# A change to a kernel

A Trainium2 kernel in raw Bass. Each change is traced through the code before it is run; then its result is given, and at the end why.

## The inputs

From the reference program:

~~~python
kernel_name = 'mk_seq_preln_d1_jaxref_r4_45c061'
~~~

The reference program's inputs, by name, type and shape:

~~~text
L0_attn_x: float32 [4, 512, 512]
L0_attn_Wq: float32 [512, 512]
L0_attn_Wk: float32 [512, 512]
L0_attn_Wv: float32 [512, 512]
L0_attn_Wo: float32 [512, 512]
L0_attn_Wg1: float32 [512, 32]
L0_attn_Wg2: float32 [32, 512]
L0_attn_norm_weight: float32 [512]
L0_ffn_gate_W_packed: int32 [4096, 256]
L0_ffn_gate_scales: float32 [4096, 16]
L0_ffn_up_W_packed: int32 [4096, 256]
L0_ffn_up_scales: float32 [4096, 16]
L0_ffn_down_W_packed: int32 [512, 2048]
L0_ffn_down_scales: float32 [512, 128]
~~~

## The kernel

This version passes the check below. Parts that the changes do not touch are left out, as marked.

~~~python
from contextlib import ExitStack
import numpy as np
import concourse.bass as bass
from concourse import mybir
from concourse.alu_op_type import AluOpType as ALU
ACT = mybir.ActivationFunctionType
F32 = mybir.dt.float32
F32R = mybir.dt.float32r
F16 = mybir.dt.float16
I32 = mybir.dt.int32
P = 128
BATCH, SEQ, EMBED = 4, 512, 512
HEADS, HD = 16, 32
MLP = 4096
KT = EMBED // P
# ... lines 16 to 55 left out
def build(nc, x, wq, wk, wv, wo, wg1, wg2, norm_w, packed, scales,
          rot, mask, decay_q, decay_k, lam_c, half, ident, out):
    ctx = ExitStack()
    with ctx:
        def sb(name, shape, dt=F32, scope=ctx):
            return scope.enter_context(nc.sbuf_tensor(name, shape, dt))
        def sem(name):
            return ctx.enter_context(nc.semaphore(name))
        acc = sb("acc", [P, TILES, EMBED])
        idt = sb("idt", [P, P])
        ws = sb("ws", [P, 2, OPS, P])
        stg = sb("stg", [P, 2 * OPS * P])
        pk = stg[:, 0:512].bitcast(I32)
        sc = stg[:, 512:1024]
        nib = stg[:, 1024:1536].bitcast(I32)
        ln1 = sb("ln1", [P, TILES, 2])
        ln2 = sb("ln2", [P, TILES, 2])
        r1 = sb("r1", [P, TILES])
        nm1 = sb("nm1", [P, TILES])
        r2 = sb("r2", [P, TILES])
        nm2 = sb("nm2", [P, TILES])
        nt_v = sb("nt_v", [P, 16])
        nt_t = sb("nt_t", [P, 16])
        bst1 = sb("bst1", [P, TILES, 6])
        with ExitStack() as early:
            w_in = sb("w_in", [P, 3, KT * 512], F32, early)
        wgh = sb("wgh", [P, 2, OPS, P], F32R)
        wgl = sb("wgl", [P, 2, OPS, P], F32R)
        wuh = sb("wuh", [P, 2, OPS, P], F32R)
        wul = sb("wul", [P, 2, OPS, P], F32R)
        wdh = sb("wdh", [P, 2, 512], F32R)
# ... lines 87 to 102 stand in the diff
            g4 = sb("g4", [P, P], F32R, att)
            g4h = sb("g4h", [P, P], F32R, att)
            rotT = sb("rotT", [P, 2, CHUNKS, HD], F32, att)
            qr = sb("qr", [P, 2, 512], F32, att)
            dqT = sb("dqT", [P, KT, P], F32, att)
            qT = sb("qT", [P, KT, P], F32, att)
            kT = sb("kT", [P, KT, P], F32, att)
            maskT = sb("maskT", [P, QB, 512], F32, att)
            vs = sb("vs", [P, 2, 512], F32, att)
# ... lines 112 to 124 stand in the diff
        hh = [sb(f"hh{n}", [P, 512], F32R) for n in range(4)]
        hl = [sb(f"hl{n}", [P, 512], F32R) for n in range(4)]
        cxa = sb("cxa", [P, 512])
        cxb = sb("cxb", [P, 512])
        xoh1 = sb("xoh1", [P, OPS, 2, 512], F32R)
        xol1 = sb("xol1", [P, OPS, 2, 512], F32R)
        with ExitStack() as att_w:
            w_hi = [sb(f"w_hi{n}", [P, KT, 512], F32R, att_w) for n in range(3)]
            w_lo = [sb(f"w_lo{n}", [P, KT, 512], F32R, att_w) for n in range(3)]
            xst = sb("xst", [P, 2 * OPS * P], F32, att_w)
        xoh0 = sb("xoh0", [P, OPS, 2, 512], F32R)
        xol0 = sb("xol0", [P, OPS, 2, 512], F32R)
        xoh, xol = [xoh0, xoh1], [xol0, xol1]
        w_hi.append(wo_h)
        w_lo.append(wo_l)
        x_stage = [xst[:]] + 4 * [ws[:].rearrange("p a s m -> p (a s m)"), stg[:]]
        def x1_group(k):
            return X1_ORDER[k // 4], 2 * (k % 4), min(2, OPS - 2 * (k % 4)), x_stage[k // 4]
        bank = [ctx.enter_context(nc.psum_tensor(f"bank{n}", [P, 512], F32)) for n in range(8)]
        BQ, BK, BS, BV, BO = bank[0], bank[1], bank[2:6], bank[6], bank[7]
        GA, GB, GC = bank[0], bank[1], bank[6]
# ... lines 146 to 148 left out
        BX = [bank[n] for n in X1_BANKS]
        s_x = [sem(f"s_x{b}") for b in range(BATCH)]
        s_xt0 = sem("s_xt0")
        s_nw = sem("s_nw")
        s_id = sem("s_id")
        s_w = [[sem(f"s_w{n}{h}") for h in "ab"] for n in range(4)]
        s_g1 = sem("s_g1")
        s_g2 = sem("s_g2")
        s_rot = sem("s_rot")
        s_tab = sem("s_tab")
        s_pk, s_sc = sem("s_pk"), sem("s_sc")
        s_out = sem("s_out")
        s_whi = sem("s_whi")
        s_wlo = sem("s_wlo")
        s_ghi = sem("s_ghi")
        s_glo = sem("s_glo")
        s_bn1 = sem("s_bn1")
        s_ln1 = sem("s_ln1")
        s_nt = sem("s_nt")
        s_ntl = sem("s_ntl")
        s_r1 = sem("s_r1")
        s_r2 = sem("s_r2")
        s_st0 = sem("s_st0")
# ... lines 172 to 177 stand in the diff
        rope_a, rope_b, rope_c = sem("rope_a"), sem("rope_b"), sem("rope_c")
        kd_done = sem("kd_done")
        qkt_ps, qt_sb, kt_sb, qd_sb = sem("qkt_ps"), sem("qt_sb"), sem("kt_sb"), sem("qd_sb")
        score_ps, prob_sb = sem("score_ps"), sem("prob_sb")
        inter_ps, o_ps, kv_ps = sem("inter_ps"), sem("o_ps"), sem("kv_ps")
        oT_sb, ob_ps = sem("oT_sb"), sem("ob_ps")
        st_scaled, st_done = sem("st_scaled"), sem("st_done")
        xg_done, sq_done, ms_done, on_done = (sem("xg_done"), sem("sq_done"), sem("ms_done"),
                                              sem("on_done"))
        ot_ps, ot_hi, ot_lo, wo_ps = sem("ot_ps"), sem("ot_hi"), sem("ot_lo"), sem("wo_ps")
        x1_done = sem("x1_done")
        bst_done, ln2_done = sem("bst_done"), sem("ln2_done")
        dq_bits, dq_f, dq_hi, dq_lo = sem("dq_bits"), sem("dq_f"), sem("dq_hi"), sem("dq_lo")
        s_sum = sem("s_sum")
        xs_done = sem("xs_done")
        x1t_ps, x1t_hi, x1t_lo = sem("x1t_ps"), sem("x1t_hi"), sem("x1t_lo")
        g_ps, g_copy, g_sum = sem("g_ps"), sem("g_copy"), sem("g_sum")
        u_ps, u_copy, u_sum = sem("u_ps"), sem("u_copy"), sem("u_sum")
        h_gelu = [sem(f"h_gelu{n}") for n in range(4)]
        h_prod = [sem(f"h_prod{n}") for n in range(4)]
        h_hi = [sem(f"h_hi{n}") for n in range(4)]
# ... lines 199 to 206 left out
        def near_end(b, c, ahead):
            return isinstance(b, int) and b * CHUNKS + c + ahead >= TILES
        def at_start(b, c):
            return isinstance(b, int) and b == 0 and c == 0
        def wait(eng, signal, count):
            if not isinstance(count, int) or count > 0:
# ... lines 213 to 269 left out
        def _(act):
            A = nc.scalar.activation
            act.dma_start(idt[:], ident).then_inc(s_id, 16)
            act.dma_start(g1_in, wg1.rearrange("(k p) n -> p k n", p=P)).then_inc(s_g1, 16)
            def weight_hi(n, slot, h):
                act.wait_ge(s_w[n][h], 16)
                A(w_hi[n][:, 2 * h:2 * h + 2, :],
                  w_in[:, slot, 1024 * h:1024 * h + 1024].rearrange("p (k n) -> p k n", k=2),
                  ACT.Copy).then_inc(s_whi, 1)
            def wo_hi():
                act.wait_ge(s_nw, 16)
                for h in range(2):
                    act.wait_ge(s_w[3][h], 16)
                for k in range(KT):
                    A(w_hi[3][:, k, :], w_in[:, 0, 512 * k:512 * k + 512], ACT.Copy,
                      scale=nw[:, k:k + 1]).then_inc(s_whi, 1)
            def norm1(t, ln):
                act.wait_ge(s_r1, ln)
                act.wait_ge(xt_ps, t)
                A(xn[:], acc[:, bass.ds(t, 1), :].rearrange("p a d -> p (a d)"), ACT.Identity,
                  bias=nm1[:, bass.ds(t, 1)], scale=r1[:, bass.ds(t, 1)]).then_inc(xn_done, 1)
# ... lines 291 to 311 stand in the diff
                    act.wait_ge(rope_c, t)
                A(qa[:, 0, :], BQ[:], ACT.Silu)
                A(qa[:, 1, :], BK[:], ACT.Silu).then_inc(qk_silu, 1)
            def v_copy(t, par):
                act.wait_ge(v_ps, t + 1)
                if not (isinstance(t, int) and t < 2):
                    act.wait_ge(o_ps, t - 1)
                A(vs[:, par, :], BV[:], ACT.Copy).then_inc(v_sb, 1)
            def tanh_gate(t):
                act.wait_ge(gate_ps, t + 1)
                act.wait_ge(xg_done, t)
                A(tg[:], BS[3][:], ACT.Tanh, scale=0.5).then_inc(gate_tanh, 1)
            def ot_copy(t):
                act.wait_ge(o_ps, t + 1)
                act.wait_ge(on_done, t)
                A(xg[:], BO[:], ACT.Copy).then_inc(oT_sb, 1)
            def square(t):
                act.wait_ge(xg_done, t + 1)
                act.wait_ge(ot_ps, t)
                A(sq[:], xg[:], ACT.Square).then_inc(sq_done, 1)
# ... lines 332 to 338 stand in the diff
            def down_hi(k, piece):
                act.wait_ge(dq_f, k + 1)
                A(wdh[:, piece, :].rearrange("p (s m) -> p s m", s=4), ws[:, piece, 0:4, :],
                  ACT.Copy).then_inc(dq_hi, 1)
            act.wait_ge(s_id, 16)
            A(tg[:, 0:1], idt[:, 0:1], ACT.Silu)
            weight_hi(0, 0, 0)
            norm1(0, 1)
            weight_hi(0, 0, 1)
            xt_hi_(0)
            weight_hi(1, 1, 0)
            weight_hi(1, 1, 1)
            norm1(1, 1)
            weight_hi(2, 2, 0)
            act.wait_ge(s_g1, 16)
# ... lines 354 to 359 stand in the diff
            A(g2s[:], g2_in, ACT.Copy).then_inc(s_ghi, 1)
            v_copy(0, 0)
            tanh_gate(0)
            def x1t_hi_(g):
                i, op, n, _ = x1_group(g)
                p, j = i // 4, i % 4
                act.wait_ge(x1t_ps, g + 1)
                A(xoh[p][:, op:op + n, :, P * j:P * j + P],
                  BX[g][:, 0:2 * n * P].rearrange("p (o a t) -> p o a t", o=n, a=2), ACT.Copy
                  ).then_inc(x1t_hi, 1)
            def qk_copies(t):
                act.wait_ge(qkt_ps, t + 1)
                act.wait_ge(score_ps, QB * t)
                A(qT[:], BS[0][:].rearrange("p (k t) -> p k t", k=KT), ACT.Copy).then_inc(qt_sb, 1)
                A(kT[:], BS[1][:].rearrange("p (k t) -> p k t", k=KT), ACT.Copy).then_inc(kt_sb, 1)
            def tile(b, c):
                t = CHUNKS * b + c
                if not at_start(b, c):
                    tanh_gate(t)
                qk_copies(t)
# ... lines 380 to 388 stand in the diff
                    xt_hi_(t + 2)
                if not near_end(b, c, 3) and t != 1:
                    norm1(t + 3, 2 if t == 0 else 3 if t < 5 else 4 if t < 9 else 5)
                if t == 0:
                    wo_hi()
                if t in UNIT_PARTS:
                    for piece in range(2):
                        if t == UNIT_PARTS[DOWN]:
                            down_hi(DOWN, piece)
                        else:
                            u = UNIT_PARTS.index(t)
                            wide_hi(u, u, wuh if u else wgh, piece)
                ot_copy(t)
                square(t)
                if t == 1:
                    norm1(t + 3, 3)
            def copy(dst, src, signal):
                A(dst, src[:], ACT.Copy).then_inc(signal, 1)
            def gelu_of(n, src):
                A(hx[n][:], src[:], ACT.Gelu_apprx_tanh).then_inc(h_gelu[n], 1)
            def high_of(n, pair):
                act.wait_ge(h_prod[n], pair + 1)
                A(hh[n][:], hx[n][:], ACT.Copy).then_inc(h_hi[n], 1)
            def x1(first, last):
                for g in range(first, last + 1):
                    x1t_hi_(g)
            def passage():
                s, t = TILES - 2, TILES - 1
# ... lines 417 to 422 stand in the diff
                x1(0, 2)
                ot_copy(s)
                x1(3, 5)
                square(s)
                x1(6, 9)
                ot_hi_(s)
                x1(10, 10)
                tanh_gate(t)
                qk_copies(t)
                x1(11, 16)
                ot_copy(t)
                x1(17, 17)
                square(t)
                act.wait_ge(g_ps, 1)
                copy(hx[C11][:], GA, g_copy)
                x1(18, 18)
                act.wait_ge(g_ps, 3)
                copy(cxb[:], GA, g_copy)
                ot_hi_(t)
                act.wait_ge(g_ps, 5)
                copy(hx[C22][:], GA, g_copy)
# ... lines 444 to 468 left out
            def pair(q, p):
                P_ = 2 * q + p
                ready = isinstance(q, int) and q == 0
                last = isinstance(q, int) and q == BLOCKS - 1
# ... lines 473 to 525 left out
        def _(dve):
            V = nc.vector
            def newton(steps, v, n, r, base, scale, eps):
                vv, tt = nt_v[:, 0:n], nt_t[:, 0:n]
                k = [0]
                def done(ins):
                    k[0] += 1
                    ins.then_inc(steps, 1)
                    dve.wait_ge(steps, base + k[0])
                done(V.tensor_scalar(vv, v, scale, eps, ALU.mult, ALU.add))
                done(V.tensor_scalar(r.bitcast(I32), vv.bitcast(I32), -0.5, RSQRT_SEED,
                                     ALU.mult, ALU.add))
                for _ in range(3):
# ... lines 539 to 541 left out
                    done(V.scalar_tensor_tensor(out=r, in0=tt, scalar=1.5, in1=r,
                                                op0=ALU.add, op1=ALU.mult))
# ... lines 544 to 552 left out
                rows = slice(first, last)
                newton(s_ntl, ln1[:, rows, 1], last - first, r1[:, rows], NT * turn, 1.0, LN_EPS)
                for t in range(first, last, CHUNKS):
                    rows = slice(t, min(t + CHUNKS, last))
                    V.scalar_tensor_tensor(out=nm1[:, rows], in0=ln1[:, rows, 0], scalar=-1.0,
                                           in1=r1[:, rows], op0=ALU.mult, op1=ALU.mult
                                           ).then_inc(s_r1, 1)
            def weight_lo(n, slot, h):
                dve.wait_ge(s_whi, 2 * n + h + 1)
                V.tensor_tensor(w_lo[n][:, 2 * h:2 * h + 2, :],
                                w_in[:, slot, 1024 * h:1024 * h + 1024]
                                .rearrange("p (k n) -> p k n", k=2),
                                w_hi[n][:, 2 * h:2 * h + 2, :].bitcast(F32),
                                ALU.subtract).then_inc(s_wlo, 1)
            def wo_lo():
                dve.wait_ge(s_nw, 16)
                for k in range(KT):
                    dve.wait_ge(s_whi, 6 + k + 1)
                    V.scalar_tensor_tensor(out=w_lo[3][:, k, :],
                                           in0=w_in[:, 0, 512 * k:512 * k + 512],
                                           scalar=nw[:, k:k + 1], in1=w_hi[3][:, k, :].bitcast(F32),
                                           op0=ALU.mult, op1=ALU.subtract).then_inc(s_wlo, 1)
# ... lines 575 to 592 stand in the diff
                dve.wait_ge(gate_tanh, t + 1)
                dve.wait_ge(on_done, t)
                V.scalar_tensor_tensor(out=xg[:], in0=tg[:], scalar=1.0, in1=BS[2][:],
                                       op0=ALU.add, op1=ALU.mult).then_inc(xg_done, 1)
            def normed(t):
                dve.wait_ge(sq_done, t + 1)
                V.tensor_reduce(ms[:], sq[:].rearrange("p (h d) -> p h d", d=HD),
                                mybir.AxisListType.X, ALU.add).then_inc(ms_done, 1)
                dve.wait_ge(ms_done, t + 1)
                newton(s_nt, ms[:], HEADS, rr[:], NT * t, 1.0 / HD, 4 * RMS_EPS)
                V.tensor_tensor(sq[:].rearrange("p (h d) -> p h d", d=HD),
                                xg[:].rearrange("p (h d) -> p h d", d=HD),
                                rr[:].unsqueeze(2).broadcast_to([P, HEADS, HD]),
# ... lines 606 to 613 stand in the diff
                wo = BS[2] if t == TILES - 1 else BS[1] if t >= TILES - 3 else BK
                V.tensor_tensor(row, row, wo[:], ALU.add).then_inc(x1_done, 1)
                dve.wait_ge(x1_done, t + 1)
                V.bn_stats(bst1[:, bass.ds(t, 1), :].rearrange("p a d -> p (a d)"), row
                           ).then_inc(bst_done, 1)
            def unit_bits(k):
                dve.wait_ge(s_pk, 16 * k + 16)
                wait(dve, dq_f, k)
                k5 = 5 * k
                V.tensor_scalar(nib, pk, 12, 0x000F0000, ALU.logical_shift_left,
                                ALU.bitwise_and).then_inc(dq_bits, 1)
                dve.wait_ge(dq_bits, k5 + 1)
                V.scalar_tensor_tensor(out=pk, in0=pk, scalar=0xF, in1=nib, op0=ALU.bitwise_and,
                                       op1=ALU.bitwise_or).then_inc(dq_bits, 1)
                dve.wait_ge(dq_bits, k5 + 2)
                V.tensor_scalar(nib, pk, 9, 0x0E000E00, ALU.logical_shift_left,
                                ALU.bitwise_and).then_inc(dq_bits, 1)
                V.tensor_scalar(pk, pk, 12, -0x7FFF8000, ALU.logical_shift_left,
                                ALU.bitwise_and).then_inc(dq_bits, 1)
                dve.wait_ge(dq_bits, k5 + 4)
                V.tensor_tensor(nib, nib, pk, ALU.bitwise_or).then_inc(dq_bits, 1)
# ... lines 635 to 655 left out
            def rope_of(b, c, t, ct):
                flat = "p a (h d) -> p (a h) d"
                dve.wait_ge(qk_silu, t + 1)
                dve.wait_ge(qkt_ps, t)
                if b is not None:
                    dve.wait_ge(kd_done, kvs(b, min(c + 1, CHUNKS - 1)))
                V.tensor_tensor(qr[:].rearrange(flat, d=HD), qa[:].rearrange(flat, d=HD),
                                rotT[:, 0, ct, :].unsqueeze(1).broadcast_to([P, 2 * HEADS, HD]),
                                ALU.mult).then_inc(rope_a, 1)
            V.memset(qdT[:], 0.0).then_inc(s_st0, 1)
            dve.wait_ge(s_xt0, 32)
            stats(0, 2)
            stats_r(0, 2, 0)
            weight_lo(0, 0, 0)
            xt_lo_(0)
            weight_lo(0, 0, 1)
            weight_lo(1, 1, 0)
            weight_lo(1, 1, 1)
            weight_lo(2, 2, 0)
            dve.wait_ge(s_ghi, 1)
            V.tensor_tensor(g1s[:, :, 2, :], g1_in, g1s[:, :, 2, :].bitcast(F32),
# ... lines 677 to 682 stand in the diff
            dve.wait_ge(s_x[0], 16)
            stats(2, 4)
            dve.wait_ge(s_ghi, 2)
            V.tensor_tensor(g2s[32:64, :], g2_in[32:64, :], g2s[32:64, :].bitcast(F32),
                            ALU.subtract).then_inc(s_glo, 1)
            stats_r(2, 4, 1)
            dve.wait_ge(s_x[1], 16)
            stats(4, 8)
            dve.wait_ge(s_tab, 16 * 5)
            def decayed_q(t):
                dve.wait_ge(qt_sb, t + 1)
                dve.wait_ge(o_ps, t)
                V.tensor_tensor(qdT[:], BS[0][:].rearrange("p (k t) -> p k t", k=KT), dqT[:],
                                ALU.mult).then_inc(qd_sb, 1)
            def masked(t):
                for r in range(QB):
                    dve.wait_ge(score_ps, QB * t + r + 1)
                    V.tensor_tensor(pr[:, r, :], BS[r][:], maskT[:, r, :],
                                    ALU.mult).then_inc(prob_sb, 1)
            def state(b, c, src):
                dve.wait_ge(kv_ps, kvs(b, c) + 1)
# ... lines 704 to 707 left out
                for v in range(2):
                    cols = slice(HD * v, HD * v + HD)
                    kv = src[:, 0:KT * 2 * HD].rearrange("p (g d) -> p g d", g=KT)[:, :, cols]
                    if c:
                        ins = V.scalar_tensor_tensor(out=st[:, :, cols], in0=kv,
                                                     scalar=halfT[:, v:v + 1], in1=st[:, :, cols],
                                                     op0=ALU.mult, op1=ALU.add)
                    else:
                        ins = V.tensor_scalar(st[:, :, cols], kv, halfT[:, v:v + 1], None, ALU.mult)
                ins.then_inc(st_done, 1)
            def x1t_lo_(g):
                i, op, n, _ = x1_group(g)
                p, j = i // 4, i % 4
                dve.wait_ge(x1t_hi, g + 1)
                if g == 2:
                    dve.wait_ge(x1t_ps, 4)
                if g == 19:
                    dve.wait_ge(wo_ps, TILES)
                part = (slice(None), slice(op, op + n), slice(None), slice(P * j, P * j + P))
                V.tensor_tensor(xol[p][part],
                                BX[g][:, 0:2 * n * P].rearrange("p (o a t) -> p o a t", o=n, a=2),
                                xoh[p][part].bitcast(F32), ALU.subtract).then_inc(x1t_lo, 1)
            def tile(b, c):
                t = CHUNKS * b + c
# ... lines 732 to 740 stand in the diff
                masked(t)
                if not at_start(b, c):
                    xt_lo_(t + 2)
                    add_x1(t - 1)
                if at_start(b, c):
                    wo_lo()
                if t == 1:
                    stats_r(4, 8, 2)
                if t == 2:
                    dve.wait_ge(s_x[2], 16)
                    stats(8, 12)
                if t == 3:
                    dve.wait_ge(s_x[3], 16)
                    stats(12, 16)
                if t == 4:
                    stats_r(8, 16, 3)
                if t == 11:
                    stats2(0)
                if t == 13:
                    stats2(1)
                if t in UNIT_BITS:
# ... lines 762 to 765 left out
                if c < CHUNKS - 1:
                    state(b, c, BV)
            def add_y(pair, rows, j):
                dve.wait_ge(y_ps, ROWS * pair + j + 1)
                row = acc[:, ROWS * rows + j, :]
                V.tensor_tensor(row, row, BY[j % 2][:], ALU.add).then_inc(y_add, 1)
            def add_y_last(j):
                dve.wait_ge(y_ps, ROWS * (PAIRS - 1) + j + 1)
                row = acc[:, ROWS + j, :]
                V.tensor_tensor(row, row, BY_LAST[j][:], ALU.add).then_inc(y_add, 1)
            def total(dst, a, b, signal):
                V.tensor_tensor(dst, a[:], b, ALU.add).then_inc(signal, 1)
            def prod(n, src, pair):
                dve.wait_ge(h_gelu[n], pair + 1)
                V.tensor_tensor(hx[n][:], hx[n][:], src[:], ALU.mult).then_inc(h_prod[n], 1)
            def low_of(n, pair):
                dve.wait_ge(h_hi[n], pair + 1)
                V.tensor_tensor(hl[n][:], hx[n][:], hh[n][:].bitcast(F32), ALU.subtract
                                ).then_inc(h_lo[n], 1)
            def up_22(pair):
                dve.wait_ge(u_copy, 3 * pair + 3)
                dve.wait_ge(u_ps, 7 * pair + 5)
                total(cxa[:], UC, cxa[:], u_sum)
                dve.wait_ge(u_sum, 3 * pair + 2)
                prod(C22, cxa, pair)
            def up_21(pair):
                dve.wait_ge(u_ps, 7 * pair + 6)
                prod(C21, UA, pair)
            def up_12(pair):
                dve.wait_ge(u_ps, 7 * pair + 7)
                total(UC[:], UC, cxb[:], u_sum)
            def x1(first, last):
                for g in range(first, last + 1):
                    x1t_lo_(g)
            def passage():
# ... lines 801 to 806 stand in the diff
                masked(s)
                x1(0, 3)
                gated(s)
                x1(4, 5)
                normed(s)
                x1(6, 6)
                add_x1(s - 1)
                x1(7, 7)
                state(BATCH - 1, s % CHUNKS, BS[0])
                x1(8, 8)
                ot_lo_(s)
                x1(9, 9)
                decayed_q(t)
                x1(10, 12)
                masked(t)
                x1(13, 17)
                gated(t)
                normed(t)
                add_x1(s)
                ot_lo_(t)
                stats2(2)
# ... lines 828 to 853 left out
            def pair(q, p):
                P_ = 2 * q + p
                ready = isinstance(q, int) and q == 0
                last = isinstance(q, int) and q == BLOCKS - 1
# ... lines 858 to 915 left out
        def _(pool):
            def rope_b_(t, c):
# ... lines 918 to 920 left out
                for s in range(2):
                    ins = nc.gpsimd.tensor_tensor(
# ... lines 923 to 926 left out
                ins.then_inc(rope_b, 1)
                pool.wait_ge(rope_a, t + 1)
                pool.wait_ge(rope_b, t + 1)
                nc.gpsimd.tensor_tensor(qr[:], qr[:], rb[:], ALU.add).then_inc(rope_c, 1)
            def decay_k_(b, c, t):
                pool.wait_ge(rope_c, t + 1)
                pool.wait_ge(kv_ps, kvs(b, c))
                nc.gpsimd.tensor_tensor(kd[:].rearrange("p (h d) -> p h d", d=HD),
# ... lines 935 to 945 left out
            def unit_sums(k, n):
                pool.wait_ge(dq_f, k + 1)
                n4 = 4 * n
                nc.gpsimd.tensor_tensor(part(S3), part(A11), part(S1), ALU.subtract
                                        ).then_inc(s_sum, 1)
                nc.gpsimd.tensor_tensor(part(S1), part(S1), part(A22), ALU.add
                                        ).then_inc(s_sum, 1)
                pool.wait_ge(s_sum, n4 + 2)
                nc.gpsimd.tensor_tensor(part(S2), part(S1), part(A11), ALU.subtract
                                        ).then_inc(s_sum, 1)
                pool.wait_ge(s_sum, n4 + 3)
                nc.gpsimd.tensor_tensor(part(S4), part(A12), part(S2), ALU.subtract
                                        ).then_inc(s_sum, 1)
            def wide_lo(k, hi, lo, pieces=(0, 1)):
                for piece in pieces:
                    pool.wait_ge(dq_hi, 2 * k + piece + 1)
                    nc.gpsimd.tensor_tensor(lo[:, piece, :, :], ws[:, piece, :, :],
                                            hi[:, piece, :, :].bitcast(F32), ALU.subtract
                                            ).then_inc(dq_lo, 1)
            def down_lo(k, pieces=(0, 1)):
                for piece in pieces:
                    pool.wait_ge(dq_hi, 2 * k + piece + 1)
                    nc.gpsimd.tensor_tensor(wdl[:, piece, :].rearrange("p (s m) -> p s m", s=4),
                                            ws[:, piece, 0:4, :],
                                            wdh[:, piece, :].bitcast(F32)
                                            .rearrange("p (s m) -> p s m", s=4), ALU.subtract
# ... lines 972 to 976 left out
            def x1_sums(n):
# ... lines 978 to 989 left out
                for t, h, op in ((ta, 0, B11), (ta, 1, B21), (tb, 0, T4), (tb, 1, B22)):
                    nc.gpsimd.tensor_scalar(x(op).rearrange("p (n m) -> p n m", n=2), half(t, h),
                                            r2[:, t:t + 1], nm2[:, t:t + 1], ALU.mult, ALU.add
# ... lines 993 to 995 left out
                nc.gpsimd.tensor_tensor(x(T1), x(T4), x(B11), ALU.subtract).then_inc(xs_done, 1)
                nc.gpsimd.tensor_tensor(x(T3), x(B22), x(T4), ALU.subtract).then_inc(xs_done, 1)
                pool.wait_ge(xs_done, done + 1)
                nc.gpsimd.tensor_tensor(x(T2), x(B22), x(T1), ALU.subtract).then_inc(xs_done, 1)
                pool.wait_ge(xs_done, done + 3)
                nc.gpsimd.tensor_tensor(x(T4), x(B21), x(T2), ALU.subtract).then_inc(xs_done, 1)
# ... lines 1002 to 1029 left out
            def pair(q, p):
                ready = isinstance(q, int) and q == 0
                last = isinstance(q, int) and q == BLOCKS - 1
# ... lines 1033 to 1042 left out
        def _(pe):
# ... lines 1044 to 1048 left out
            def project(dst, n, halves=None, x=(xth, xtl)):
                for k in range(KT):
                    if halves and k in (0, 2):
                        pe.wait_ge(halves[0], halves[1] + k // 2)
                    ins = split3(dst[:], (x[0][:, k, :], x[1][:, k, :]),
                                 (w_hi[n][:, k, :], w_lo[n][:, k, :]), k == 0, k == KT - 1)
                return ins
            def transposes(dst, src):
                for k in range(KT):
                    ins = pe.transpose(dst[:, P * k:P * k + P], src[:, P * k:P * k + P], idt[:])
                return ins
            def x_transpose(t):
                pe.wait_ge(xn_done, t + 1)
                if isinstance(t, int) and t == 1:
                    transposes(BO, xn).then_inc(xt_ps, 1)
                    return
                if isinstance(t, int) and t == 2:
                    pe.wait_ge(xt_lo, 2)
                    transposes(BO, xn).then_inc(xt_ps, 1)
                    return
                pe.wait_ge(v_sb, t)
                transposes(BV, xn).then_inc(xt_ps, 1)
            def qk_transpose(t):
                pe.wait_ge(rope_c, t + 1)
                transposes(BS[0], qr[:, 0, :])
                transposes(BS[1], qr[:, 1, :]).then_inc(qkt_ps, 1)
            def q_ready(t):
                pe.wait_ge(xt_hi, t + 1)
                pe.wait_ge(xt_lo, t + 1)
                pe.wait_ge(qk_silu, t)
            def q_part(k, x=(xth, xtl)):
                split3(BQ[:], (x[0][:, k, :], x[1][:, k, :]), (w_hi[0][:, k, :], w_lo[0][:, k, :]),
                       k == 0, k == KT - 1)
            def x_of(t):
                return (oth, otl) if t == 1 else (xth, xtl)
            def k_project(t):
                pe.wait_ge(qk_silu, t)
                if not (isinstance(t, int) and t < 3):
                    pe.wait_ge(x1_done, t - 2)
                first = isinstance(t, int) and t == 0
# ... lines 1089 to 1100 stand in the diff
                project(BV, 2, (s_wlo, 5) if first else None, x_of(t)).then_inc(v_ps, 1)
            def gate2(t):
                pe.wait_ge(g_lo, t + 1)
                pe.wait_ge(prob_sb, QB * t)
                pe.matmul(BS[3][:], g4[:], g2s[:], start=True, stop=True).then_inc(gate_ps, 1)
            def o_transpose(t):
                pe.wait_ge(on_done, t + 1)
                transposes(BO, sq).then_inc(ot_ps, 1)
            def o_ready(t):
                pe.wait_ge(ot_lo, t + 1)
                if not (isinstance(t, int) and t == 0):
                    pe.wait_ge(x1_done, t)
            def o_part(k, dst):
                ins = split3(dst[:], (oth[:, k, :], otl[:, k, :]),
                             (w_hi[3][:, k, :], w_lo[3][:, k, :]), k == 0, k == KT - 1)
                if k == KT - 1:
                    ins.then_inc(wo_ps, 1)
            def scores(g):
                for r in range(QB):
                    ins = pe.matmul(BS[r][:, P * g:P * g + P], kT[32 * r:32 * r + 32, g, :],
                                    qT[32 * r:32 * r + 32, g, :], start=True, stop=True)
                    if g == KT - 1:
                        ins.then_inc(score_ps, 1)
            def inter():
                for g in range(KT):
                    for v in range(2):
                        rows = slice(2 * HD * v, 2 * HD * v + 2 * HD)
                        ins = pe.matmul(BO[rows, P * g:P * g + P], st[rows, g, :], qdT[rows, g, :],
                                        start=(g == 0), stop=False, skip_group_check=True)
                ins.then_inc(inter_ps, 1)
            def intra(t, c):
                pe.wait_ge(prob_sb, QB * t + QB)
                for g in range(KT):
                    for r in range(QB):
                        h = QB * g + r
                        ins = pe.matmul(BO[HD * r:HD * r + HD, P * g:P * g + P],
# ... lines 1137 to 1140 left out
                ins.then_inc(o_ps, 1)
            def kv_product(b, c, dst):
                pe.wait_ge(kd_done, kvs(b, c) + 1)
                for g in range(KT):
                    for v in range(2):
                        w = 2 * HD
                        heads = slice(w * (2 * g + v), w * (2 * g + v) + w)
                        ins = pe.matmul(dst[w * v:w * v + w, w * g:w * g + w], kd[:, heads],
                                        vs[:, c % 2, heads], start=True, stop=True)
                ins.then_inc(kv_ps, 1)
            def o_back(t):
                pe.wait_ge(oT_sb, t + 1)
                for k in range(KT):
                    ins = pe.transpose(BS[2][:, P * k:P * k + P], xg[:, P * k:P * k + P], idt[:])
                ins.then_inc(ob_ps, 1)
            def x1(first, last):
                for g in range(first, last + 1):
# ... lines 1158 to 1162 left out
                    for k in range(2 * n):
                        ins = pe.transpose(BX[g][:, P * k:P * k + P],
                                           src[:, 256 * op + P * k:256 * op + P * k + P], idt[:])
                    ins.then_inc(x1t_ps, 1)
            def product(dst, w, slot, p, op, start, signal):
                for a in range(2):
# ... lines 1169 to 1173 left out
                    ins = pe.matmul(dst[:], w_l, x_h, start=False, stop=a == 1,
                                    skip_group_check=True)
                ins.then_inc(signal, 1)
# ... lines 1177 to 1180 left out
            def cleared(n):
                for _ in range(n):
                    pe.matmul(BV[:], qdT[:, 0, :], qdT[:].rearrange("p k t -> p (k t)"),
# ... lines 1184 to 1188 left out
            cleared_bank = BO
# ... lines 1190 to 1203 left out
            q_ready(1)
            for k in range(KT):
                q_part(k, x_of(1))
            pe.wait_ge(s_glo, 2)
            gate2(0)
            def tile(b, c):
                t = CHUNKS * b + c
                qk_transpose(t)
                k_project(t + 1)
                if at_start(b, c):
                    x_transpose(2)
                gate1(t + 1)
                if at_start(b, c):
                    pe.wait_ge(v_sb, 1)
                else:
                    pe.wait_ge(st_done, kvs(b, c))
                v_project(t + 1)
                if not at_start(b, c):
                    o_transpose(t - 1)
                pe.wait_ge(qt_sb, t + 1)
                pe.wait_ge(kt_sb, t + 1)
# ... lines 1225 to 1231 stand in the diff
                    x_transpose(t + 2)
                if at_start(b, c):
                    q_ready(2)
                    for k in range(KT):
                        q_part(k)
                else:
                    pe.wait_ge(qk_silu, t + 2)
                    if t == 1:
                        pe.wait_ge(s_wlo, 10)
                    o_ready(t - 1)
                    for k in range(KT):
                        o_part(k, BK)
                if c:
                    pe.wait_ge(st_done, kvs(b, c))
                    inter()
                intra(t, c)
                if c < CHUNKS - 1:
                    pe.wait_ge(v_sb, t + 2)
                    pe.wait_ge(xt_lo, t + 3)
                    kv_product(b, c, BV)
                if at_start(b, c):
                    gate2(1)
                    o_back(0)
                    return
                if c < CHUNKS - 1:
                    o_back(t)
                q_ready(t + 2)
                for k in range(KT):
                    if c == CHUNKS - 1 and k == 2:
                        o_back(t)
                    q_part(k)
                gate2(t + 1)
            def passage():
                s, t, b = TILES - 2, TILES - 1, BATCH - 1
                c = t % CHUNKS
                qk_transpose(s)
                k_project(t)
                gate1(t)
                o_transpose(s - 1)
                pe.wait_ge(st_done, kvs(b, c - 1))
                v_project(t)
                pe.wait_ge(qt_sb, s + 1)
# ... lines 1274 to 1280 stand in the diff
                x1(0, 0)
                pe.wait_ge(ot_lo, s)
                inter()
                pe.wait_ge(v_sb, t + 1)
                x1(1, 2)
                intra(s, c - 1)
                x1(3, 3)
                gate2(t)
                x1(4, 4)
                o_back(s)
                x1(5, 6)
                for k in range(KT):
                    o_part(k, BS[1])
                x1(7, 7)
                kv_product(b, c - 1, BS[0])
                x1(8, 8)
                o_transpose(s)
                x1(9, 10)
                pe.wait_ge(x1_done, s)
                pe.wait_ge(st_done, kvs(b, c))
                qk_transpose(t)
# ... lines 1302 to 1310 left out
                pe.wait_ge(ot_lo, t)
# ... lines 1312 to 1321 left out
                for k in range(KT):
                    o_part(k, BS[1])
# ... lines 1324 to 1332 left out
                pe.wait_ge(ot_lo, t + 1)
                pe.wait_ge(xg_done, t + 1)
                for k in range(KT):
                    o_part(k, BS[2])
# ... lines 1337 to 1367 left out
            def down(pair, p, j, dst, order=(0, 1), halves=(True, True)):
                n = j // 4
                for r in order:
# ... lines 1371 to 1373 left out
                    ins = split3(dst[:], (hh[h][:, P * (j % 4):P * (j % 4) + P],
                                          hl[h][:, P * (j % 4):P * (j % 4) + P]),
                                 (wdh[:, r, :], wdl[:, r, :]), r == order[0], r == order[1])
                if halves[1]:
                    ins.then_inc(y_ps, 1)
            def pair(q, p):
                P_ = 2 * q + p
                ready = isinstance(q, int) and q == 0
# ... lines 1382 to 1496 left out
~~~

## The check

Each version is built for the chip and then run in the instruction-level simulator with its race detector on. The run must end, and the outputs must be finite and agree with the reference within bounds. A version can fail by a data race, a semaphore race, a deadlock, NaN or inf, wrong values, a read of memory that it has not written, or a refusal by the build. The simulator fills memory that was never written with NaN and refuses most reads of bytes that still belong to an earlier tile. The race detector takes semaphore waits and drains, with what follows from them, as order. Queue order serves between TensorE's matmuls and transposes, except in the row-tile case below; on another engine it does not order a compute instruction's write after an earlier compute instruction's read, whatever the distance. It also counts as data races, when nothing orders them, two engines on one PSUM bank and 32-partition quadrant, reads included; two matmuls from different row tiles of one tiling mode into one bank and quadrant; and two Pool instructions in which different Q7 cores both read or both write the same 16 partitions, the cores being counted from each operand's start partition. A wait on an engine's compute instruction covers its earlier compute instructions. Most reads of SBUF or PSUM bytes last written under another tensor's name are refused, padding included.

## Change 1, to the kernel above

~~~diff
--- before.py
+++ after.py
@@ -87,16 +87,15 @@
         wdl = sb("wdl", [P, 2, 512], F32R)
         with ExitStack() as att:
             xn = sb("xn", [P, 512], F32, att)
-            xth = sb("xth", [P, KT, P], F32R, att)
+            xt = sb("xt", [P, 2, KT, P], F32R, att)
             sq = sb("sq", [P, 512], F32, att)
-            oth = sb("oth", [P, KT, P], F32R, att)
+            ot = sb("ot", [P, 2, KT, P], F32R, att)
             wo_h = sb("wo_h", [P, KT, 512], F32R, att)
             wo_l = sb("wo_l", [P, KT, 512], F32R, att)
             xg = sb("xg", [P, 512], F32, att)
             tg = sb("tg", [P, 512], F32, att)
             rb = sb("rb", [P, 2, 512], F32, att)
             qa = sb("qa", [P, 2, 512], F32, att)
-            xtl = sb("xtl", [P, KT, P], F32R, att)
             kd = sb("kd", [P, 512], F32, att)
             g1s = sb("g1s", [P, KT, 4, HD], F32R, att)
             g2s = sb("g2s", [P, 512], F32R, att)
@@ -112,13 +111,15 @@
             qdT = sb("qdT", [P, KT, P], F32, att)
             st = sb("st", [P, KT, 2 * HD], F32, att)
             pr = sb("pr", [P, QB, 512], F32, att)
-            otl = sb("otl", [P, KT, P], F32R, att)
             nw = sb("nw", [P, KT], F32, att)
             dkT = sb("dkT", [P, HEADS], F32, att)
             lamT = sb("lamT", [P, KT], F32, att)
             halfT = sb("halfT", [P, 2], F32, att)
             ms = sb("ms", [P, HEADS], F32, att)
             rr = sb("rr", [P, HEADS], F32, att)
+            gs = sb("gs", [P, 2, P], F32, att)
+            xth, xtl = xt[:, 0, :, :], xt[:, 1, :, :]
+            oth, otl = ot[:, 0, :, :], ot[:, 1, :, :]
             g1_in = pr[:, 1, 0:KT * HD].rearrange("p (k d) -> p k d", k=KT)
             g2_in = pr[:, 0, :]
         hx = [sb(f"hx{n}", [P, 512]) for n in range(4)]
@@ -172,6 +173,7 @@
         xn_done = sem("xn_done")
         xt_ps, xt_hi, xt_lo = sem("xt_ps"), sem("xt_hi"), sem("xt_lo")
         qk_ps, g1_ps, v_ps, gate_ps = sem("qk_ps"), sem("g1_ps"), sem("v_ps"), sem("gate_ps")
+        g1_sb, gate_sum = sem("g1_sb"), sem("gate_sum")
         g_hi, g_lo = sem("g_hi"), sem("g_lo")
         qk_silu = sem("qk_silu")
         v_sb, gate_tanh = sem("v_sb"), sem("gate_tanh")
@@ -291,21 +293,25 @@
             def xt_hi_(t):
                 act.wait_ge(xt_ps, t + 1)
                 if t == 1:
-                    A(oth[:], BO[:].rearrange("p (k t) -> p k t", k=KT), ACT.Copy
+                    A(oth, BO[:].rearrange("p (k t) -> p k t", k=KT), ACT.Copy
                       ).then_inc(xt_hi, 1)
                     return
                 if t == 2:
                     act.wait_ge(v_ps, 1)
-                    A(xth[:], BO[:].rearrange("p (k t) -> p k t", k=KT), ACT.Copy
+                    A(xth, BO[:].rearrange("p (k t) -> p k t", k=KT), ACT.Copy
                       ).then_inc(xt_hi, 1)
                     return
                 act.wait_ge(v_ps, t)
-                A(xth[:], BV[:].rearrange("p (k t) -> p k t", k=KT), ACT.Copy).then_inc(xt_hi, 1)
+                A(xth, BV[:].rearrange("p (k t) -> p k t", k=KT), ACT.Copy).then_inc(xt_hi, 1)
             def gate_low(t):
+                act.wait_ge(gate_sum, t + 1)
+                act.wait_ge(gate_ps, t)
+                A(g4h[96:128, :], gs[96:128, 1, :], ACT.Copy)
+                A(g4[0:96, :], gs[0:96, 1, :], ACT.Copy).then_inc(g_hi, 1)
+            def gate_copy(t):
                 act.wait_ge(g1_ps, t + 1)
-                act.wait_ge(gate_ps, t)
-                A(g4h[96:128, :], BS[3][96:128, 0:P], ACT.Copy)
-                A(g4[0:96, :], BS[3][0:96, 0:P], ACT.Copy).then_inc(g_hi, 1)
+                act.wait_ge(gate_sum, t)
+                A(gs[:, 0, :], BS[3][:, 0:P], ACT.Copy).then_inc(g1_sb, 1)
             def silu_qk(t):
                 act.wait_ge(qk_ps, t + 1)
                 if not (isinstance(t, int) and t == 0):
@@ -332,7 +338,7 @@
             def ot_hi_(t):
                 act.wait_ge(ot_ps, t + 1)
                 act.wait_ge(wo_ps, t)
-                A(oth[:], BO[:].rearrange("p (k t) -> p k t", k=KT), ACT.Copy).then_inc(ot_hi, 1)
+                A(oth, BO[:].rearrange("p (k t) -> p k t", k=KT), ACT.Copy).then_inc(ot_hi, 1)
             def wide_hi(k, n, dst, piece):
                 act.wait_ge(s_sum, 4 * n + 4)
                 A(dst[:, piece, :, :], ws[:, piece, :, :], ACT.Copy).then_inc(dq_hi, 1)
@@ -354,6 +360,7 @@
             A(g1s[:], g1_in.unsqueeze(2).broadcast_to([P, KT, 4, HD]), ACT.Copy).then_inc(s_ghi, 1)
             weight_hi(2, 2, 1)
             silu_qk(0)
+            gate_copy(0)
             xt_hi_(1)
             gate_low(0)
             act.wait_ge(s_g2, 16)
@@ -380,9 +387,10 @@
                 if at_start(b, c):
                     norm1(2, 2)
                 silu_qk(t + 1)
-                gate_low(t + 1)
+                gate_copy(t + 1)
                 if at_start(b, c):
                     xt_hi_(2)
+                gate_low(t + 1)
                 v_copy(t + 1, (c + 1) % 2)
                 if not at_start(b, c):
                     ot_hi_(t - 1)
@@ -417,6 +425,7 @@
                 tanh_gate(s)
                 qk_copies(s)
                 silu_qk(t)
+                gate_copy(t)
                 gate_low(t)
                 ot_hi_(s - 1)
                 v_copy(t, t % 2)
@@ -575,18 +584,23 @@
             def xt_lo_(t):
                 dve.wait_ge(xt_hi, t + 1)
                 if t == 1:
-                    V.tensor_tensor(otl[:], BO[:].rearrange("p (k t) -> p k t", k=KT),
-                                    oth[:].bitcast(F32), ALU.subtract).then_inc(xt_lo, 1)
+                    V.tensor_tensor(otl, BO[:].rearrange("p (k t) -> p k t", k=KT),
+                                    oth.bitcast(F32), ALU.subtract).then_inc(xt_lo, 1)
                     return
                 if t == 2:
-                    V.tensor_tensor(xtl[:], BO[:].rearrange("p (k t) -> p k t", k=KT),
-                                    xth[:].bitcast(F32), ALU.subtract).then_inc(xt_lo, 1)
+                    V.tensor_tensor(xtl, BO[:].rearrange("p (k t) -> p k t", k=KT),
+                                    xth.bitcast(F32), ALU.subtract).then_inc(xt_lo, 1)
                     return
-                V.tensor_tensor(xtl[:], BV[:].rearrange("p (k t) -> p k t", k=KT),
-                                xth[:].bitcast(F32), ALU.subtract).then_inc(xt_lo, 1)
+                V.tensor_tensor(xtl, BV[:].rearrange("p (k t) -> p k t", k=KT),
+                                xth.bitcast(F32), ALU.subtract).then_inc(xt_lo, 1)
+            def sum_gate(t):
+                dve.wait_ge(g1_sb, t + 1)
+                dve.wait_ge(g_hi, t)
+                V.tensor_tensor(gs[:, 1, :], gs[:, 0, :], BS[3][:, P:2 * P], ALU.add
+                                ).then_inc(gate_sum, 1)
             def gate_low(t):
                 dve.wait_ge(g_hi, t + 1)
-                V.tensor_tensor(g4[96:128, :], BS[3][96:128, 0:P], g4h[96:128, :].bitcast(F32),
+                V.tensor_tensor(g4[96:128, :], gs[96:128, 1, :], g4h[96:128, :].bitcast(F32),
                                 ALU.subtract).then_inc(g_lo, 1)
             def gated(t):
                 dve.wait_ge(ob_ps, t + 1)
@@ -606,8 +620,8 @@
                                 ALU.mult).then_inc(on_done, 1)
             def ot_lo_(t):
                 dve.wait_ge(ot_hi, t + 1)
-                V.tensor_tensor(otl[:], BO[:].rearrange("p (k t) -> p k t", k=KT),
-                                oth[:].bitcast(F32), ALU.subtract).then_inc(ot_lo, 1)
+                V.tensor_tensor(otl, BO[:].rearrange("p (k t) -> p k t", k=KT),
+                                oth.bitcast(F32), ALU.subtract).then_inc(ot_lo, 1)
             def add_x1(t):
                 dve.wait_ge(wo_ps, t + 1)
                 row = acc[:, bass.ds(t, 1), :].rearrange("p a d -> p (a d)")
@@ -677,6 +691,7 @@
                             ALU.subtract).then_inc(s_glo, 1)
             weight_lo(2, 2, 1)
             dve.wait_ge(s_rot, 16)
+            sum_gate(0)
             rope_of(None, 0, 0, 0)
             xt_lo_(1)
             gate_low(0)
@@ -732,9 +747,10 @@
                 if not at_start(b, c):
                     normed(t - 1)
                 decayed_q(t)
-                gate_low(t + 1)
+                sum_gate(t + 1)
                 if at_start(b, c):
                     xt_lo_(2)
+                gate_low(t + 1)
                 rope_of(b, c, t + 1, (c + 1) % CHUNKS)
                 if not at_start(b, c):
                     ot_lo_(t - 1)
@@ -801,6 +817,7 @@
                 s, t = TILES - 2, TILES - 1
                 normed(s - 1)
                 decayed_q(s)
+                sum_gate(t)
                 gate_low(t)
                 ot_lo_(s - 1)
                 rope_of(BATCH - 1, s % CHUNKS, t, t % CHUNKS)
@@ -1089,12 +1106,11 @@
                 project(BK, 1, (s_wlo, 3) if first else None, x_of(t)).then_inc(qk_ps, 1)
             def gate1(t):
                 pe.wait_ge(gate_tanh, t)
-                xh, xl = x_of(t)
+                x = ot if isinstance(t, int) and t == 1 else xt
                 for k in range(KT):
-                    g1 = g1s[:, k, :, :].rearrange("p r d -> p (r d)")
-                    pe.matmul(BS[3][:, 0:P], g1, xh[:, k, :], start=(k == 0), stop=False)
-                    ins = pe.matmul(BS[3][:, 0:P], g1, xl[:, k, :], start=False,
-                                    stop=(k == KT - 1))
+                    ins = pe.matmul(BS[3][:, 0:2 * P].rearrange("p (a t) -> p a t", a=2),
+                                    g1s[:, k, :, :].rearrange("p r d -> p (r d)"), x[:, :, k, :],
+                                    start=(k == 0), stop=(k == KT - 1))
                 ins.then_inc(g1_ps, 1)
             def v_project(t):
                 first = isinstance(t, int) and t == 0
@@ -1225,7 +1241,7 @@
                 pe.wait_ge(qd_sb, t + 1)
                 if not at_start(b, c):
                     pe.wait_ge(xg_done, t)
-                pe.wait_ge(g_lo, t + 2)
+                pe.wait_ge(gate_sum, t + 2)
                 for g in range(KT):
                     scores(g)
                 if not at_start(b, c):
@@ -1274,7 +1290,7 @@
                 pe.wait_ge(kt_sb, s + 1)
                 pe.wait_ge(qd_sb, s + 1)
                 pe.wait_ge(xg_done, s)
-                pe.wait_ge(g_lo, t + 1)
+                pe.wait_ge(gate_sum, t + 1)
                 for g in range(KT):
                     scores(g)
                 pe.wait_ge(qk_silu, t + 1)
~~~

### Trace

1. Diff, hunk by hunk.
- SBUF: `xth`+`xtl` become `xt` [P,2,KT,P] and `oth`+`otl` become `ot`. Each is 4 KiB per partition, placed where the high half stood. The old `xtl` and `otl` slots go, and `gs` (1 KiB) is added at the end of `att`.
- Semaphores: `g1_sb` and `gate_sum` are new.
- ACT: `gate_copy` moves BS[3] columns 0:128 to `gs[:,0]`; `gate_low` reads `gs[:,1]`; calls are added in the prologue, `tile` and `passage`, and reordered in `tile`.
- DVE: `sum_gate` adds `gs[:,0]` and BS[3] columns 128:256 into `gs[:,1]`; `gate_low` reads `gs`; calls are added and reordered likewise.
- PE: `gate1` is four matmuls with N=256; scores wait on `gate_sum` instead of `g_lo`.

2. Gate data path. Both halves of BS[3] 0:256 are written by `gate1` (1 KiB, one bank; x is [P,2,P], the output [P,2,128]). `start=(k == 0)` clears the bank and k=1..3 accumulate. xh·g1 and xl·g1 now land in separate columns and `sum_gate` adds them, so the value is the same sum. `sum_gate` has one PSUM input and one SBUF input, which the Trainium skill's PSUM page allows. In `gate_low` both SBUF inputs and the output start at partition 96.

3. Do ACT and DVE meet in bank BS[3]? `gate_copy(t)` increments `g1_sb`, and `sum_gate` has `wait_ge(g1_sb, t + 1)`, so they are serial. Scores overwrite BS[3] only after `gate_sum` t+2 (tile t), which covers both reads. This closes.

4. Is `gs` rewritten too early? `gs[:,0]`: `gate_copy(t)` waits `gate_sum` t. `gs[:,1]`: ACT's reads are covered by `wait_ge(g_hi, t)`. DVE's own earlier read in `gate_low(t-1)` is not ordered by its queue. The chain is `g_lo` t → `gate2(t-1)` → `gate_ps` → `tanh_gate(t-1)` → `gate1(t)` via `gate_tanh` t → `g1_ps` → `g1_sb` → `sum_gate(t)`. Ordered.

5. Deadlock? Prologue: ACT `gate_copy(0)`, `xt_hi_(1)`, `gate_low(0)`; DVE `sum_gate(0)`, rope, `xt_lo_(1)`, `gate_low(0)`. Tile 0: `gate_copy(1)` needs `gate1(1)`, which PE issues before `v_project(1)`; `xt_hi_(2)` needs `v_ps` 1 and `x_transpose(2)`, also earlier. A middle tile, t=6: ACT `gate_copy(7)`, DVE `sum_gate(7)`, ACT `gate_low(7)`, DVE `gate_low(7)`; PE's scores need only `gate_sum` 8, and `gate2(7)` comes later. Passage, t=15, has the same order. No cycle appears.

6. The layout shift. `hx = [...]` stands at the indentation outside `with ExitStack() as att:`, so it and what follows reuse the space of `att` from its base. Offsets in KiB from that base:
- Later tensors (unchanged): `hx` 0-8, `hh` 8-16, `hl` 16-24, `cxa` 24-26, `cxb` 26-28, `xoh1` from 28.
- `att` before: `xn` 0, `xth` 2, `sq` 4, `oth` 6, `wo_h` 8-16, `wo_l` 16-24, `xg` 24-26, `tg` 26-28, `rb` 28-32, `qa` 32-36, `xtl` 36-38, `kd` 38.
- `att` after: `xn` 0-2, `xt` 2-6, `sq` 6-8, `ot` 8-12, `wo_h` 12-20, `wo_l` 20-28, `xg` 28-30, `tg` 30-32, `rb` 32-36, `qa` 36-40, `kd` 40-42.
Formerly `cxb` lay exactly on `tg` and `xoh1` began on `rb`. Now `cxb` lies on `wo_l[:, 3, :]`, and the first op of `xoh1` lies on `xg` and `tg`. The overlay was tied to lifetimes, so each must be rechecked.

7. `cxb` against `wo_l`. ACT in `passage`: `act.wait_ge(g_ps, 3)`, `copy(cxb[:], GA, g_copy)`, later `ot_hi_(t)`. PE: `pe.wait_ge(ot_lo, t + 1)`, then `o_part(k, BS[2])`, which reads `w_lo[3][:, k, :]`, that is `wo_l`. `ot_lo` 16 comes from DVE's `ot_lo_(15)`, which waits for `ot_hi` 16, issued by ACT after the `cxb` copy. A wait on an engine's compute instruction covers its earlier compute instructions, so the copy always precedes this read. At k=3 PE therefore reads bytes last written under the name `cxb`. That read is refused on every schedule reaching it. Formerly `cxb` covered `tg`, whose last reader `gated(15)` was past by `square(t)`'s `xg_done` wait.

8. `xoh1` against `xg` and `tg`. Groups 16 to 19 take `X1_ORDER[4]`, whose value is left out. A hint that they have p=1: `if g == 19: dve.wait_ge(wo_ps, TILES)` guards exactly such an overlay. With OPS=7, `xol1` is 56-84, its op 6 begins at 80, and the old `otl` was 79-81, read by `o_part(15)`. If p=1, ACT's x1(11,16) writes op 0 of `xoh1`, 128 columns at 28+j/2 and 30+j/2 KiB, inside the new `xg` and `tg`. It does so after `tanh_gate(15)` filled `tg`. DVE's `gated(15)` follows and reads `tg[:]`: another refused read, earlier than step 7. Its order is fixed: `gated` waits `ob_ps` 16, hence `oT_sb` 16, hence ACT's `ot_copy(15)`, after x1(11,16).

9. Is there also a race there? `ot_copy(15)` writes `xg` after `o_ps` 16 and `on_done` 15, while DVE's `x1t_lo_(16)` reads `xoh1` after `x1t_hi` 17. No printed wait orders the two. So under p=1 this pair is also a possible data race, or a read of `xoh1` bytes already rewritten as `xg`, depending on PE lines left out.

10. Remaining places. The `hx` entries now meet `xt` and `sq` at other indices, but C11 and C22 are defined in left-out lines. Whether `cxb`'s write also races `o_part(14)`'s read of `wo_l` depends on where the left-out gate products stand. The growth from `gs` is 1 KiB at the end of `att`; the total cannot be formed.

11. Weighing. The gate change itself is sound. Grouping the buffers moved `wo_l`, `xg` and `tg` under tensors already written in `passage`. Certain from printed lines: PE reads `wo_l[:, 3, :]` after `cxb` was written there; probably DVE reads `tg` under `xoh1` before that. The rival is the unordered pair of step 9, which rests on the unseen order table. The forecast is a refused read of bytes that hold another tensor's data, with a data race in the same overlay as second choice.

Verdict before the run: it reads memory that it has not written, or goes out of bounds (chance of passing: 4 in 100).

### Result

The version failed with a data race.

~~~text
RaceCondition: Single-core race (core 0)
WRITE(xg) without proper synchronization with prior op READ(xoh1) which is DVE instruction #587, but this WRITE is only synchronized with DVE instructions through #583.
Prior Instruction I-2428 : DVE TensorTensor wait:S[x1t_hi]>=17 out=[dt.float32r@xol1_set:[[7168, 128], [512, 4], [1, 128]]] in=[dt.float32@bank5_set:[[512, 128], [1, 512]], dt.float32@xoh1_set:[[7168, 128], [512, 4], [1, 128]]] op=AluOpType.subtract  update:S[x1t_lo]++1
Current Instruction I-815 : ACT Activation wait:S[on_done]>=15 out=[dt.float32@xg_set:[[512, 128], [1, 512]]] in=[dt.float32@bank7_set:[[512, 128], [1, 512]], 0, 1, 0] func=ActivationFunctionType.Copy  update:S[oT_sb]++1
~~~

## Trying a fix

Step 9: ACT's I-815, `ot_copy(15)`, writes `xg` synchronized only through DVE #583, while `x1t_lo_(16)`, I-2428, reads `xoh1` as #587. Every late-read overlay, steps 7 and 8 included, can be restored with `xt` and `ot` moved and everything from `wo_h` to `pr` at its old offsets.

~~~diff
--- before.py
+++ after.py
@@ -87,8 +87,7 @@
         wdl = sb("wdl", [P, 2, 512], F32R)
         with ExitStack() as att:
-            xn = sb("xn", [P, 512], F32, att)
             xt = sb("xt", [P, 2, KT, P], F32R, att)
             sq = sb("sq", [P, 512], F32, att)
-            ot = sb("ot", [P, 2, KT, P], F32R, att)
+            gs = sb("gs", [P, 4, P], F32, att)
             wo_h = sb("wo_h", [P, KT, 512], F32R, att)
             wo_l = sb("wo_l", [P, KT, 512], F32R, att)
@@ -97,4 +96,5 @@
             rb = sb("rb", [P, 2, 512], F32, att)
             qa = sb("qa", [P, 2, 512], F32, att)
+            xn = sb("xn", [P, 512], F32, att)
             kd = sb("kd", [P, 512], F32, att)
             g1s = sb("g1s", [P, KT, 4, HD], F32R, att)
@@ -112,4 +112,5 @@
             st = sb("st", [P, KT, 2 * HD], F32, att)
             pr = sb("pr", [P, QB, 512], F32, att)
+            ot = sb("ot", [P, 2, KT, P], F32R, att)
             nw = sb("nw", [P, KT], F32, att)
             dkT = sb("dkT", [P, HEADS], F32, att)
@@ -118,5 +119,4 @@
             ms = sb("ms", [P, HEADS], F32, att)
             rr = sb("rr", [P, HEADS], F32, att)
-            gs = sb("gs", [P, 2, P], F32, att)
             xth, xtl = xt[:, 0, :, :], xt[:, 1, :, :]
             oth, otl = ot[:, 0, :, :], ot[:, 1, :, :]
~~~

`xg` and `tg` return to 24-28 KiB, under `cxa` and `cxb`; `wo_l` leaves `cxb`. `xt` takes 0-4, padded `gs` 6-8, `xn` 36-38 and `ot` 79-83. Group 19's low write over `ot` waits for `wo_ps` 16. The small tables end near 83.3, below 84. The main risk is an unseen early write to `hx`, or a left-out staging order; both seem unlikely because `xt` and `gs` are dead before the gate products. Chance of passing: 88 in 100.

The patched version passed the check.

By the offsets, `xg` no longer lies under `xoh1`, and the run bears this out; no chip ran the patched version. It cures the fault: `xg` and `xoh1` no longer share bytes, and no wait was added. It gives up 1 KiB of padding in `gs` and keeps the whole gate change. That `xt` and `gs` are dead before the gate products rests partly on left-out lines. So does the safety of group 18, whose ops of `xol1` end at 80 KiB and whose low write, for `j` of 2 or 3, would touch `ot` before the wait of group 19; the old `otl` lay on the same bytes, 79-81. No hunk was tested alone.

## Why change 1 failed

The rule, from the check, is that a write after another engine's read of the same bytes needs an order that follows from semaphore waits or drains. Before the change `xoh1` began on `rb`, whose last reads precede `rope_c` 16; `qkt_ps` 16 follows, and ACT's `qk_copies(15)` waits for it before writing group 16.

A chip would be harmed: the Trainium skill's overview calls the engines unsynchronized, and even in the best order `ot_copy(15)` destroys `xoh1` data before the later products, which stand in left-out lines.

The trace in hindsight. Step 11 went wrong in ranking. Step 9 named the exact pair, yet it became second choice because it "rests on the unseen order table". Step 8's refused `tg` read rests on the same table and was still put forward.

Events order them. ACT's `ot_copy(15)` comes before `ob_ps` 16, which `gated(15)` needs, so the unordered `xg` write is met before the `tg` read of step 8, and before the `o_part(k, BS[2])` of step 7. A wait alone would not have been a repair, since the copy would still overwrite `xoh1` data.

The `g == 19` hint in step 8 pointed to p=1, and the message bears it out. Steps 7 and 8 remain likely further refusals that no run reached; the patched version has neither overlay, since `cxb` lies on `tg` and `xoh1` begins on `rb` again.

To carry over. When a tensor in a scope whose space is reused grows or moves, list which later tensor falls on each shifted one. Look across each overlay for accesses with no order between them and for data overwritten while it is still needed, and rank the faults by the event that comes first.
